# A change to a kernel

A Trainium2 kernel in raw Bass. Each change is traced through the code before it is run; then its result is given, and at the end why.

## The inputs

The reference program's inputs, by name, type and shape:

~~~text
L0_attn_X: float32 [4, 1024, 256]
L0_attn_Wq: float32 [256, 256]
L0_attn_Wk: float32 [256, 256]
L0_attn_Wv: float32 [256, 256]
L0_attn_Wo: float32 [256, 256]
L0_ffn_SU_ug: float32 [256]
L0_ffn_SU_dp: float32 [1024]
L0_ffn_Wscale_ug: float32 [2048]
L0_ffn_Wscale_dp: float32 [256]
L0_ffn_W_up: float32 [1024, 256]
L0_ffn_W_gate: float32 [1024, 256]
L0_ffn_W_down: float32 [256, 1024]
~~~

## The kernel

This version passes the check below. Parts that the changes do not touch are left out, as marked.

~~~python
import concourse.bass as bass
from concourse import mybir
from contextlib import ExitStack
F32 = mybir.dt.float32
F32R = mybir.dt.float32r
BF16 = mybir.dt.bfloat16
ALU = mybir.AluOpType
ACT = mybir.ActivationFunctionType
AX = mybir.AxisListType
P = 128
B, T, D, H, DH = (4, 1024, 256, 16, 16)
INTER = 1024
SCALE = DH ** (-0.5)
EPS = 1e-05
CH = 512
NTOK = B * T
NCHUNK = NTOK // CH
QC = T // CH
TPC = CH // P
DC = D // P
IB = INTER // P
TB = T // P
HG = 4
NG = H // HG
NU = B * NG
NPAIR = HG // 2
SLOT = 64
ROWS = 3 * DH
IMAGES = 2 * DH
VW = 2 * DH
HALF = DH // 2
# ... lines 32 to 34 left out
LAST = NCHUNK - 1
TILES = []
for i in range(TB):
# ... lines 38 to 67 left out
ORDER = (3, 4, 5, 0, 6, 1, 7, 2)
FFN_ORDER = (4, 0, 1, 2, 3, 5, 6, 7)
# ... lines 70 to 73 left out
for n in range(NEARLY + 1):
    todo = gates_and_ups(n) + downs(n)
    for k, numbers in ((2 * n + 1, (0, 0, 4, 4)), (2 * n + 2, (4, 4, 0, 0)), (2 * n + 3, (4, 4))):
        if k >= NCHUNK:
# ... lines 78 to 91 left out
for k in range(NCHUNK):
    for place, turn in enumerate((('Q', k), ('K', k), ('X', k + 1), ('V', k))):
        sequence += [turn] if turn != ('X', NCHUNK) else []
# ... lines 95 to 117 left out
LATE_HALVES = ((PV_BANK, slice(0, CH // 2)), (5, slice(CH // 2, CH)))
END = round_of(NU - 1, 0)
FIN = ((LAST - 1, slice(0, CH)), (LAST, slice(0, CH // 2)), (LAST, slice(CH // 2, CH)))
CHAIN = [{'load': -3, 'recip': -2, 'keep': -1, 'spread': 0, 'scale': 1, 'high': 2, 'low': 2, 'more': 3, 'piece': 5,
          'sum': 5, 'out': 6},
         {'load': 5, 'recip': 6, 'keep': 7, 'spread': 8, 'scale': 9, 'high': 10, 'low': 10, 'more': 11, 'piece': 12,
# ... lines 124 to 129 left out
for what, later in (('load', -2), ('recip', -1), ('keep', -1), ('spread', 0), ('scale', 1), ('high', 2), ('low', 2)):
    chain_at[END + later, what] = LAST - 1
for what, later in (('load', 1), ('recip', 1), ('keep', 2), ('spread', 2), ('scale', 2), ('high', 3), ('low', 3)):
    chain_at[END + later, what] = LAST
groups_of = lambda ch: NG - 1 if ch >= LAST - 1 else NG
rows_of = lambda ch, o: HG * DH * min(NG // DC, groups_of(ch) - NG // DC * o)
# ... lines 136 to 158 left out
for n in range(NEARLY, NCHUNK):
    todo += [j for j in left_over if j[0] != 'down'] if n == NEARLY else gates_and_ups(n)
    turns = [('turn', n + 1, d) for d in range(DC)] if n + 1 < NCHUNK else []
# ... lines 162 to 230 left out
        for late, to in ((late_act, acts), (late_dve, dves)):
# ... lines 232 to 314 left out
    give(('divide', LAST, m), PAIR_B[m - 1:m])
for o in range(DC):
    bank_of['piece', LAST, o, 1] = PAIR_A[o]
    give(('piece', LAST, o, 1), (PAIR_A[o],))
    bank_of['piece', LAST, o, 2] = LATE_HALVES[o][0]
HID_AT = 16512
WUG_AT = 69248
NA, NUP = (3, 2)
QK_LOADS = 8
class Shared:
    def __init__(self, nc, ctx):
        sb = lambda name, shape, dt=F32: ctx.enter_context(nc.sbuf_tensor(name, shape, dt))
        sem = lambda name: ctx.enter_context(nc.semaphore(name))
        self.raw = sb('raw', [P, 2 * IB * CH])
        self.hid_hi = nc.alloc_sbuf_tensor_at('hid_hi', [P, IB, CH], F32R, offset=HID_AT)
        self.hid_lo = nc.alloc_sbuf_tensor_at('hid_lo', [P, IB, CH], F32R, offset=HID_AT + 4 * IB * CH)
        self.ident = sb('ident', [P, P])
        self.tri = sb('tri', [P, CH])
        self.one_hot = sb('one_hot', [P, 2 * P], BF16)
        self.mask = sb('mask', [P, 2 * P], BF16)
        self.q_s = [sb('q_s0', [P, QC, NPAIR, CH], F32R)]
        self.k_s = [sb('k_s0', [P, QC, NPAIR, CH], F32R)]
        self.wug_hi = sb('wug_hi', [P, DC, 2 * INTER], F32R)
        self.wug_lo = sb('wug_lo', [P, DC, 2 * INTER], F32R)
        self.late = nc.alloc_sbuf_tensor_at('late', [P, 5 * DC, CH], F32, offset=WUG_AT)
        self.wd_hi = sb('wd_hi', [P, IB, D], F32R)
        self.wd_lo = sb('wd_lo', [P, IB, D], F32R)
        self.xh = sb('xh1', [P, DC, CH], F32R)
        self.xl = sb('xl1', [P, DC, CH], F32R)
        self.a_sb = sb('a_sb', [P, NA, CH])
        self.u_sb = sb('u_sb', [P, NUP, CH])
        self.y_sb = sb('y_sb', [P, DC, CH])
        self.half_gate = sb('half_gate', [P, IB])
        self.half_both = sb('half_both', [P, IB])
# ... lines 349 to 354 stand in the diff
        self.gate_ok, self.up_ok, self.t_ok, self.a_ok, self.u_ok = (
            sem('gate_ok'), sem('up_ok'), sem('t_ok'), sem('a_ok'), sem('u_ok'))
        self.hid_ok, self.hh_ok, self.hl_ok, self.down_ok = (sem('hid_ok'), sem('hh_ok'), sem('hl_ok'), sem('down_ok'))
        self.ty_ok, self.y_ok = (sem('ty_ok'), sem('y_ok'))
        self.y_out = [sem(f'y_out{o}') for o in range(DC)]
def load_qk(eng, scr, q, k, v, half, done):
    b, g = divmod(v, NG)
    for which, dst, lead, tail in ((0, q, DH, 0), (1, k, 0, IMAGES)):
        for e in range(2):
            for row, n in ((SLOT * e + lead, IMAGES), (SLOT * e + tail, DH)):
                src = scr['qk'][which, b, half, 0:n, g, e, :, :]
                eng.dma_start(dst[row:row + n, half, :, :].bitcast(F32), src).then_inc(done, 16)
def ffn_features(pe, ps, sh, bank, ib, first_col, done):
    cols = slice(first_col + ib * P, first_col + (ib + 1) * P)
    terms = [(w, a, d) for d in range(DC)
             for w, a in ((sh.wug_hi, sh.xh), (sh.wug_hi, sh.xl), (sh.wug_lo, sh.xh))]
    for m, (w, a, d) in enumerate(terms):
        last = pe.matmul(ps[:, bank, :], w[:, d, cols], a[:, d, :], start=m == 0, stop=m == len(terms) - 1)
    last.then_inc(done, 1)
def ffn_down(pe, ps, sh, bank, n, o, q):
    per = IB // QUARTERS
    pe.wait_ge(sh.hl_ok, nth_hid(n, per * (q + 1)))
    cols = slice(o * P, (o + 1) * P)
# ... lines 378 to 382 left out
def gate_tanh(act, ps, sh, bank, n, ib):
# ... lines 384 to 387 left out
    act.activation(sh.a_sb[:, m % NA, :], ps[:, bank, :], ACT.Tanh, scale=sh.half_gate[:, ib:ib + 1]).then_inc(sh.t_ok, 1)
def take_up(act, ps, sh, bank, n, ib):
# ... lines 390 to 393 left out
    act.mul(sh.u_sb[:, m % NUP, :], ps[:, bank, :], sh.half_both[:, ib:ib + 1]).then_inc(sh.u_ok, 1)
def outer_tanh(act, ps, sh, bank, n, o):
# ... lines 396 to 398 left out
    act.activation(sh.y_sb[:, o, :], ps[:, bank, :], ACT.Tanh, scale=sh.half_down[:, o:o + 1]).then_inc(sh.ty_ok, 1)
# ... lines 400 to 426 left out
def first_block(nc, ps, io, scr, sh):
# ... lines 428 to 430 left out
    with ctx:
        sb = lambda name, shape, dt=F32: ctx.enter_context(nc.sbuf_tensor(name, shape, dt))
        sem = lambda name: ctx.enter_context(nc.semaphore(name))
# ... lines 434 to 444 left out
        wqkv = sb('wqkv_raw', [P, DC, 3 * D])
        wqkv_hi = sb('wqkv_hi', [P, DC, 3 * D], F32R)
        wqkv_lo = sb('wqkv_lo', [P, DC, 3 * D], F32R)
        wd = sh.raw[:, 0:2 * IB * D].rearrange('p (s i n) -> p s i n', s=2, i=IB)
        wug = sh.raw[:, 2 * IB * D:].rearrange('p (s d n) -> p s d n', s=NUG, d=DC)
        x_sb = sb('x_sb', [P, 2, TPC, D])
# ... lines 451 to 459 left out
        v_st = sb('v_st', [P, 2, NG, 2, HG * DH])
# ... lines 461 to 466 left out
        ones_ok, ident_ok, ones_set = (sem('ones_ok'), sem('ident_ok'), sem('ones_set'))
# ... lines 468 to 479 left out
        halves = (slice(0, TPC // 2), slice(TPC // 2, TPC))
# ... lines 481 to 487 left out
        def _(eng):
            def load_table(half):
                cols = slice(half * CH, (half + 1) * CH)
                eng.dma_start(table[:, :, cols], io['table'][:, :, cols]).then_inc(table_in[half], 16)
            def store_kinds(k, which):
                b, half = divmod(ORDER[k], QC)
                for n in range(4):
                    if n == 0:
                        eng.wait_ge(kind_hi_ok[which], k + 1)
                    if n == 2:
                        eng.wait_ge(kind_lo_ok[which], k + 1)
                    dst = scr['qk'][which, b, half, n * HALF:(n + 1) * HALF, :, :, :, :]
                    eng.dma_start(dst.rearrange('r g e x t -> (r g e x) t'),
                                  kinds[which][:, n, :].bitcast(F32)).then_inc(sh.qk_out[which], 16)
# ... lines 502 to 520 left out
            for k in range(NCHUNK):
                if k:
                    store_kinds(k - 1, 1)
                if k + 2 < NCHUNK:
# ... lines 525 to 527 left out
                if k == 6:
                    eng.wait_ge(ones_set, 1)
                    for which in range(2):
                        eng.wait_ge(sh.qk_out[which], 16 * 4 * 6)
                    for half in range(QC):
                        load_qk(eng, scr, sh.q_s[0], sh.k_s[0], 0, half, sh.qk_in[0][half])
# ... lines 534 to 542 left out
        def _(pool):
# ... lines 544 to 549 left out
            def rotate(c, which):
                pool.wait_ge(turned, 2 * c + which + 1)
                r = rot[which]
                pool.tensor_tensor(r[:, 0, 0, :], r[:, 0, 0, :], r[:, 0, 1, :], op=ALU.subtract)
                pool.tensor_tensor(r[:, 1, 0, :], r[:, 1, 0, :], r[:, 1, 1, :], op=ALU.add).then_inc(rot_ok[which], 1)
            def queries_low(c):
                pool.wait_ge(kind_hi_ok[0], c + 1)
                pool.wait_ge(rot_ok[0], c + 1)
                pool.tensor_tensor(kinds[0][:, 2:4, :], rot[0][:, :, 0, :], kinds[0][:, 0:2, :].bitcast(F32),
                                   op=ALU.subtract).then_inc(kind_lo_ok[0], 1)
            def fold_down(stage):
                step = 1 << stage
                pool.wait_ge(d_in, 16)
                if stage:
                    pool.wait_ge(d_fold, stage)
                src, dst = (wd[:, i].rearrange('p (a two b) n -> p a two b n', two=2, b=step)
                            for i in (stage % 2, 1 - stage % 2))
                for o, op in ((0, ALU.add), (1, ALU.subtract)):
# ... lines 568 to 573 stand in the diff
            pool.memset(sh.tri[:, :], 0.0).then_inc(ones_ok, 1)
            pool.wait_ge(ones_ok, 1)
            pool.affine_select(out=sh.ident[:, :], in_=sh.ident[:, :], compare_op=ALU.not_equal, fill=1.0, base=0,
                               pattern=[[-1, P]], channel_multiplier=1).then_inc(ident_ok, 1)
            pool.affine_select(out=sh.tri[:, CH - P:CH], in_=sh.tri[:, CH - P:CH], compare_op=ALU.is_ge, fill=NEG,
                               base=0, pattern=[[-1, P]], channel_multiplier=1)
            rsqrt(0)
            pool.affine_select(out=sh.mask[:, :], in_=sh.mask[:, :], compare_op=ALU.is_ge, fill=NEG, base=SLOT,
                               pattern=[[-1, 2 * P]], channel_multiplier=1)
            pool.affine_select(out=sh.one_hot[:, :], in_=sh.one_hot[:, :], compare_op=ALU.not_equal, fill=1.0, base=SLOT,
                               pattern=[[-1, 2 * P]], channel_multiplier=1)
            pool.wait_ge(wq_hi, 2)
            pool.tensor_tensor(wqkv_lo[:, :, 2 * D:], wqkv[:, :, 2 * D:], wqkv_hi[:, :, 2 * D:].bitcast(F32),
                               op=ALU.subtract).then_inc(wv_ok, 1)
            rsqrt(1)
# ... lines 589 to 591 left out
            for k in range(NCHUNK):
                for place in range(PLACES):
                    if place == 0:
                        rotate(k, 0)
                    if place == 2 and k + 2 < NCHUNK:
# ... lines 597 to 608 left out
                if k == 2:
                    pool.memset(sh.q_s[0][:, :, :, :].bitcast(F32), 0.0)
                    pool.memset(sh.k_s[0][:, :, :, :].bitcast(F32), 1.0).then_inc(ones_set, 1)
        @block.tensor
        def _(pe):
# ... lines 614 to 632 left out
            def transposes(c):
# ... lines 634 to 636 left out
                for d in range(DC):
                    for t in range(TPC):
                        last = pe.transpose(ps[:, bank + d, t * P:(t + 1) * P], x_sb[:, c % 2, t, d * P:(d + 1) * P],
                                            sh.ident[:, :])
                last.then_inc(xt_ok, 1)
            def features(c, which):
                turn = ('QK'[which], c)
# ... lines 644 to 646 left out
                for o in range(DC):
                    cols = slice((2 * which + o) * P, (2 * which + o + 1) * P)
# ... lines 649 to 654 left out
            def values(c):
# ... lines 656 to 658 left out
                for n in range(2):
                    for t in range(2):
                        tok = slice((2 * n + t) * P, (2 * n + t + 1) * P)
                        terms = [(a, w, d) for d in range(DC)
                                 for a, w in ((xh[par], wqkv_hi), (xh[par], wqkv_lo), (xl[par], wqkv_hi))]
                        for m, (a, w, d) in enumerate(terms):
                            last = pe.matmul(ps[:, bank + n, t * D:(t + 1) * D], a[:, d, tok], w[:, d, 2 * D:],
# ... lines 666 to 708 left out
            for k in range(NCHUNK):
# ... lines 710 to 720 left out
                if k + 1 < NCHUNK:
# ... lines 722 to 731 left out
        def _(act):
            def normalise(c):
                act.wait_ge(x_in[c % 2], 32 * (c // 2 + 1))
                act.wait_ge(centred, c + 1)
                for t in range(TPC):
                    last = act.activation(x_sb[:, c % 2, t, :], x_sb[:, c % 2, t, :], ACT.Identity,
                                          bias=sh.shift_x[:, ORDER[c], t:t + 1],
                                          scale=sh.rstd[:, ORDER[c], t:t + 1])
                last.then_inc(xn_ok, 1)
            def take_xh(c):
# ... lines 742 to 748 left out
                act.copy(xh[c % 2][:, :, :], ps[:, bank:bank + 2, :]).then_inc(xh_ok, 1)
            def kinds_high(c, which):
                act.wait_ge(rot_ok[which], c + 1)
                if c:
                    act.wait_ge(sh.qk_out[which], 16 * 4 * c)
                act.copy(kinds[which][:, 0:2, :], rot[which][:, :, 0, :]).then_inc(kind_hi_ok[which], 1)
            def take_v(c, n):
# ... lines 756 to 758 left out
                act.copy(v_st[:, n], ps[:, pair_at['V', c] + n, :].rearrange(
                    'p (t g n) -> p g t n', t=2, g=NG)).then_inc(v_taken, 1)
            def weights_high(i):
# ... lines 762 to 764 left out
                if i < NUG:
                    for o in range(DC):
                        cols = slice(UG_PARTS[i] * PART, (UG_PARTS[i] + 1) * PART)
                        last = act.mul(sh.wug_hi[:, o, cols], ps[:, bank + o, :], su_ug_s[:, o:o + 1])
                else:
                    for k in range(4):
                        ib = 4 * (i - NUG) + k
                        last = act.mul(sh.wd_hi[:, ib, :], ps[:, bank + k // 2, k % 2 * D:(k % 2 + 1) * D],
# ... lines 773 to 777 left out
            act.dma_start(wqkv[:, :, 0:2 * D], src[:, :, 0:2 * D]).then_inc(qkv_in[0], 16)
            act.dma_start(wqkv[:, :, 2 * D:], src[:, :, 2 * D:]).then_inc(qkv_in[1], 16)
            act.dma_start(wd[:, 0], io['wd'].rearrange('(c p) n -> p c n', p=P)).then_inc(d_in, 16)
            act.wait_ge(zeros_ok, 1)
            act.copy(table_set[:, :], zeros[:, 0:1])
            normalise(0)
            act.wait_ge(qkv_in[0], 16)
            act.copy(wqkv_hi[:, :, 0:2 * D], wqkv[:, :, 0:2 * D]).then_inc(wq_hi, 1)
# ... lines 786 to 789 left out
            act.copy(wqkv_hi[:, :, 2 * D:], wqkv[:, :, 2 * D:]).then_inc(wq_hi, 1)
# ... lines 791 to 793 left out
            def hidden_high(n, ib):
# ... lines 795 to 797 left out
                act.copy(sh.hid_hi[:, ib, :], sh.a_sb[:, nth_hid(n, ib) % NA, :]).then_inc(sh.hh_ok, 1)
# ... lines 799 to 811 left out
            for k in range(NCHUNK):
                if k:
                    kinds_high(k - 1, 1)
                if k + 1 < NCHUNK:
# ... lines 816 to 820 left out
                if k + 1 < NCHUNK:
# ... lines 822 to 830 left out
        def _(dve):
# ... lines 832 to 852 left out
            def turn(c, which):
                bank = pair_at['QK'[which], c]
                half = ORDER[c] % QC
                pos = slice(half * CH, (half + 1) * CH)
                dve.wait_ge(table_in[half], 16)
                dve.wait_ge(qk_ok, 2 * c + which + 1)
                if c:
                    dve.wait_ge(kind_lo_ok[which], c)
                dve.tensor_tensor(rot[which][:, 0], ps[:, bank:bank + 2, :], table[:, 0:2, pos], op=ALU.mult)
                dve.tensor_tensor(rot[which][:, 1], ps[:, bank:bank + 2, :], table[:, 1:3, pos],
                                  op=ALU.mult).then_inc(turned, 1)
            def kinds_low(c, which):
                dve.wait_ge(kind_hi_ok[which], c + 1)
                dve.tensor_tensor(kinds[which][:, 2:4, :], rot[which][:, :, 0, :], kinds[which][:, 0:2, :].bitcast(F32),
                                  op=ALU.subtract).then_inc(kind_lo_ok[which], 1)
# ... lines 868 to 873 left out
            def weights_low(i):
                bank = pair_at['W', i]
                dve.wait_ge(w_hi, i + 1)
                if i < NUG:
                    for o in range(DC):
                        cols = slice(UG_PARTS[i] * PART, (UG_PARTS[i] + 1) * PART)
                        last = dve.scalar_tensor_tensor(sh.wug_lo[:, o, cols], ps[:, bank + o, :], su_ug_s[:, o:o + 1],
                                                        sh.wug_hi[:, o, cols].bitcast(F32), ALU.mult, ALU.subtract)
                else:
                    for k in range(4):
                        ib = 4 * (i - NUG) + k
                        last = dve.scalar_tensor_tensor(sh.wd_lo[:, ib, :], ps[:, bank + k // 2, k % 2 * D:(k % 2 + 1) * D],
# ... lines 886 to 888 left out
            def weights_rest():
                dve.wait_ge(wq_hi, 1)
                dve.tensor_tensor(wqkv_lo[:, :, 0:2 * D], wqkv[:, :, 0:2 * D], wqkv_hi[:, :, 0:2 * D].bitcast(F32),
# ... lines 892 to 905 left out
            dve.tensor_scalar_mul(su_ug_s[:, :], su_ug[:, :], float(D) ** (-0.5)).then_inc(scale_ok, 1)
# ... lines 907 to 918 left out
            for k in range(NCHUNK):
# ... lines 920 to 925 left out
                if k + 1 < NCHUNK:
                    take_xl(k + 1)
                if k + 2 < NCHUNK:
# ... lines 929 to 937 left out
def second_block(nc, ps, io, scr, sh):
# ... lines 939 to 942 left out
    with ctx:
        sb = lambda name, shape, dt=F32: ctx.enter_context(nc.sbuf_tensor(name, shape, dt))
        sem = lambda name: ctx.enter_context(nc.semaphore(name))
        q_s = sh.q_s + [sb('q_s1', [P, QC, NPAIR, CH], F32R)]
        k_s = sh.k_s + [sb('k_s1', [P, QC, NPAIR, CH], F32R)]
        v_raw = sb('v_raw', [P, TB, HG * DH])
        v_ones = [sb(f'v_ones{i}', [P, TB, HG, VW]) for i in range(2)]
        wo_hi = sb('wo_hi', [P, DC, D], F32R)
        wo_lo = sb('wo_lo', [P, DC, D], F32R)
        shift = sb('shift', [HG * TPC, 2, QC, P], F32R)
        mx = sb('mx', [P, 2, 3, HG, TPC])
        mx_high = sb('mx_high', [P, 2, HG, TPC])
        probs = sb('probs', [P, 2, NPAIR, 2, CH])
        o_raw = [sb(f'o_raw{c}', [P, CH]) for c in range(QC)]
        x_sb = sb('x_ffn', [P, TPC, D])
# ... lines 958 to 964 left out
        wo = res[:, :, 0:D]
        wo_end = res[:, 0, D:2 * D]
        end_hi = sb('end_hi', [P, D], F32R)
        end_lo = sb('end_lo', [P, D], F32R)
        to_rows = sb('to_rows', [P, P])
        fin_hi, fin_lo = (q_s[0][:, half, :, :] for half in range(2))
        late = lambda m: sh.late[:, DC * m:DC * (m + 1), :]
        weights_low = sh.wug_lo[:, :, :].rearrange('p d (s n) -> p (d s) n', n=CH)
        spread_of = lambda ch: late(2) if ch == LAST else spread[:, :, :]
        heads_of = lambda ch: late(3) if ch == LAST else late(4) if ch == LAST - 1 else o_in[:, :, :]
        high_of = lambda ch: weights_low[:, DC:2 * DC, :] if ch == LAST else o_hi[:, :, :]
        low_of = lambda ch: weights_low[:, 2 * DC:3 * DC, :] if ch == LAST else o_lo[:, :, :]
        rest = sh.late[:, 0:2 * DC, :].rearrange('p (s o) n -> p s o n', s=2)
        gate_of = lambda ch, o: (sh.y_sb[:, o, :] if ch == LAST else rest[:, 0, o, :] if ch == LAST - 1
                                 else spread[:, o, :])
        x_of = lambda ch, o: (rest[:, 1, o, :] if ch == LAST
                              else x_sb[:, 2 * o:2 * o + 2, :].rearrange('p t d -> p (t d)') if ch == LAST - 1
                              else o_in[:, o, :])
# ... lines 983 to 989 stand in the diff
        scored, exp_ok, cut, pv_ok, o_taken = (
            sem('scored'), sem('exp_ok'), sem('cut'), sem('pv_ok'), sem('o_taken'))
        v_in, v_set = (sem('v_in'), sem('v_set'))
        o_out = [[sem(f'o_out{c}{i}') for i in range(2)] for c in range(QC)]
        x_in, xn_ok, xt_ok, xh_ok, xl_ok = (sem('xb_in'), sem('xbn_ok'), sem('xbt_ok'), sem('xbh_ok'), sem('xbl_ok'))
        sums_in, heads_in, spread_in, more_in, inv_out = (
            [sem(f'{name}{i}') for i in range(2)] for name in ('sums_in', 'heads_in', 'spread_in', 'more_in', 'inv_out'))
        inv_ok, scaled, high, low = (sem('inv_ok'), sem('scaled'), sem('o_high'), sem('o_low'))
        early_low = sem('early_low')
        piece_ok, gated_ok, res_ok = (sem('piece_ok'), sem('gated_ok'), sem('res_ok'))
        res_out = [sem(f'res_out{o}') for o in range(DC)]
        zero_ok, end_in, rows_ok, rest_in = (sem('zero_ok'), sem('end_in'), sem('rows_ok'), sem('rest_in'))
        sums_ok, inverted, divided, fin_high, fin_low = (
            sem('sums_ok'), sem('inverted'), sem('divided'), sem('fin_high'), sem('fin_low'))
        last_ok = [sem(f'last_ok{i}') for i in range(2)]
        block = ctx.enter_context(nc.Block())
        ups = lambda z: sorted([j for j, at in pool_round.items() if at == z], key=lambda j: nth_hid(*j[1:])) if z >= 0 else [
            j for j in jobs_in(LAST, PLACES - 1) if j[0] == 'up']
        nth_x = lambda n: n - NEARLY - 1
        def heads_stored(eng, u, c):
            b, g = divmod(u, NG)
            eng.wait_ge(o_out[c][b % 2], 16 * (NG * (b // 2) + g + 1))
        end_bank = lambda m, o: bank_of['piece', LAST, o, m] if m else bank_of['piece', LAST - 1, o]
        def add_last_x(eng, m, o):
            cols = FIN[m][1]
            eng.wait_ge(gated_ok, DC * (LAST + m - 1) + o + 1)
            eng.wait_ge(rest_in, 48)
            eng.tensor_tensor(res_of(LAST, o)[:, cols], res_of(LAST, o)[:, cols], x_of(LAST, o)[:, cols],
                              op=ALU.add).then_inc(last_ok[m - 1], 1)
        @block.sync
        def _(eng):
            def load_unit(v, half):
# ... lines 1022 to 1027 stand in the diff
                b, g = divmod(v, NG)
                eng.dma_start(v_raw[:, :, :], scr['v'][b, g]).then_inc(v_in, 16)
            def load_rows(v, c):
                eng.wait_ge(shift_ok, QC * v + c + 1)
                for e in range(2):
                    row = SLOT * e + ROWS
                    heads = slice(NPAIR * TPC * e, NPAIR * TPC * (e + 1))
                    eng.dma_start(q_s[v % 2][row:row + 1, c, :, :].bitcast(F32),
                                  shift[heads, v % 2, c, :].bitcast(F32)).then_inc(row_in[c][v % 2], 16)
            def store_heads(u, c):
                b, g = divmod(u, NG)
                eng.wait_ge(o_taken, QC * u + c + 1)
                eng.dma_start(scr['heads'][QC * b + c, g], o_raw[c][:, :]).then_inc(o_out[c][b % 2], 16)
            def load_x(n):
                if nth_x(n):
                    eng.wait_ge(xt_ok, DC * nth_x(n))
                eng.dma_start(x_sb[:, :, :], x_d[FFN_ORDER[n]]).then_inc(x_in, 16)
            def load_heads(ch):
# ... lines 1046 to 1048 left out
                heads = scr['heads'][ch, 0:n].rearrange('g (h r) n -> g h r n', h=HG)
                if ch >= LAST - 1:
                    eng.wait_ge(sh.gate_ok, IB * NCHUNK)
                    eng.wait_ge(sh.up_ok, IB * NCHUNK)
                elif ch:
                    eng.wait_ge(res_ok, DC * ch)
                src = heads[:, :, DH, :].rearrange('g h (k n) -> (g h) k n', n=SUMS)
                eng.dma_start(sums[0:n * P // NG, ch % 2], src).then_inc(sums_in[ch % 2], 16)
                for o in range(DC):
                    src = heads[NG // DC * o:min(NG // DC * (o + 1), n), :, 0:DH, :].rearrange('g h r n -> (g h) r n')
                    eng.dma_start(heads_of(ch)[0:rows_of(ch, o), o, :], src).then_inc(heads_in[ch % 2], 16)
            def keep_inverse(ch):
                eng.wait_ge(inv_ok, ch + 1)
                n = groups_of(ch)
                eng.dma_start(scr['inv'][ch, 0:HG * n].rearrange('h (k n) -> (h k) n', n=SUMS),
                              inverse[0:n * P // NG, ch % 2]).then_inc(inv_out[ch % 2], 16)
            def spread_inverse(ch):
# ... lines 1066 to 1068 left out
                for o in range(DC):
                    heads = rows_of(ch, o) // DH
                    src = scr['inv'][ch, H // DC * o:H // DC * o + heads, :].rearrange('h (one n) -> h one n', one=1)
                    eng.dma_start(spread_of(ch)[0:rows_of(ch, o), o, :],
                                  src.to_broadcast([heads, DH, CH])).then_inc(spread_in[ch % 2], 16)
            def load_rest():
                eng.wait_ge(sh.gate_ok, IB * NCHUNK)
                eng.wait_ge(sh.up_ok, IB * NCHUNK)
# ... lines 1077 to 1085 left out
                for o in range(DC):
                    eng.wait_ge(sh.y_out[o], 16 * (NTH_FFN[ch] + 1))
                eng.dma_start(spread_of(ch), scr['gate'][ch].rearrange('o p n -> p o n')).then_inc(more_in[ch % 2], 16)
                eng.dma_start(heads_of(ch), xt_d[ch]).then_inc(more_in[ch % 2], 16)
            def store_out(ch, o):
                eng.wait_ge(res_ok, DC * ch + o + 1)
                eng.dma_start(out_d[ch, o], res_of(ch, o)).then_inc(res_out[o], 16)
            def store_last(m, o):
                eng.wait_ge(last_ok[m - 1], o + 1)
                cols = FIN[m][1]
                eng.dma_start(out_d[LAST, o][:, cols], res_of(LAST, o)[:, cols]).then_inc(res_out[o], 16)
            load_x(NEARLY + 1)
            for which in range(2):
                eng.wait_ge(sh.qk_out[which], 16 * 4 * NCHUNK)
                eng.wait_ge(sh.v_out[which], 16 * NCHUNK)
# ... lines 1101 to 1107 stand in the diff
                    load_unit(v, 1)
                if r == 1:
                    if 2 <= v < NU:
                        store_heads(v - 2, 1)
                    if v < NU:
                        load_v(v)
                if z == 0:
                    eng.dma_start(wo, io['wo'].rearrange('(c p) n -> p c n', p=P)).then_inc(wo_in, 16)
                if z == 1:
                    eng.wait_ge(zero_ok, 1)
                    for h in range(HG):
                        row = DH * (HG * (NG - 1) + h)
                        eng.dma_start(wo_end[VW * h:VW * h + DH, :], io['wo'][row:row + DH, :]).then_inc(end_in, 16)
                if r == 2 and 1 <= v < NU:
                    store_heads(v - 1, 0)
# ... lines 1123 to 1148 left out
                for n in range(NEARLY + 2, NCHUNK):
# ... lines 1150 to 1156 left out
            for o in range(DC):
                eng.wait_ge(res_out[o], 16 * (NCHUNK + 1))
        @block.gpsimd
        def _(pool):
            def cut_ahead(u, s, p):
                if not diagonal(s):
                    return
                pool.wait_ge(exp_ok, NPAIR * nth_step(u, s) + p + 1)
                n = len(STEPS[s][1])
                if n == 1:
                    part = probs[:, nth_step(u, s) % 2, p, :, 0:P]
                    pattern = [[0, 2], [1, P]]
                else:
                    part = probs[:, nth_step(u, s) % 2, p].rearrange('p e (x n) -> p e x n', x=n)[:, :, :, 0:P]
                    pattern = [[0, 2], [0, n], [1, P]]
                pool.affine_select(out=part, in_=part, compare_op=ALU.is_ge, fill=0.0, base=0, pattern=pattern,
                                   channel_multiplier=-1).then_inc(cut, 1)
            def hidden_high(n, ib):
                wait_hidden(pool, sh, n, ib)
# ... lines 1176 to 1181 stand in the diff
                                 v_raw[:, :, :].rearrange('p t (h d) -> p t h d', d=DH)).then_inc(v_set, 1)
            def scale_heads(ch):
                pool.wait_ge(heads_in[ch % 2], 16 * DC * (ch // 2 + 1))
                pool.wait_ge(spread_in[ch % 2], 16 * DC * (ch // 2 + 1))
                for rows, o in parts_of(ch):
                    last = pool.tensor_tensor(heads_of(ch)[rows, o], heads_of(ch)[rows, o], spread_of(ch)[rows, o],
                                              op=ALU.mult)
                last.then_inc(scaled, 1)
            def low_part(ch):
                pool.wait_ge(high, ch + 1)
                pool.wait_ge(scaled, ch + 1)
                for rows, o in parts_of(ch):
                    last = pool.tensor_tensor(low_of(ch)[rows, o], heads_of(ch)[rows, o],
                                              high_of(ch)[rows, o].bitcast(F32), op=ALU.subtract)
                last.then_inc(low, 1)
            def add_x(ch, o):
                pool.wait_ge(gated_ok, DC * ch + o + 1)
                if ch == LAST - 1:
                    pool.wait_ge(rest_in, 48)
# ... lines 1201 to 1215 stand in the diff
                if now:
                    for p in range(NPAIR):
                        cut_ahead(*now, p)
                for j in ups(z - 1):
                    hidden(pool, sh, *j[1:])
                    if z - 1 >= NR - 1:
                        hidden_high(*j[1:])
                if now:
# ... lines 1224 to 1231 stand in the diff
                    take_values(v)
                if at(z, 'low') is not None and at(z, 'low') < LAST - 1:
                    low_part(at(z, 'low'))
                if at(z, 'scale') is not None and at(z, 'scale') < LAST:
                    scale_heads(at(z, 'scale'))
                if at(z, 'sum') is not None:
                    for o in range(DC):
                        add_x(at(z, 'sum'), o)
            for o in range(DC):
                add_x(LAST - 1, o)
            pool.wait_ge(fin_high, 2)
            pool.wait_ge(divided, 2)
            pool.tensor_tensor(fin_lo[:, LAST % QC, FIN[1][1]], o_raw[LAST % QC][:, FIN[1][1]],
                               fin_hi[:, LAST % QC, FIN[1][1]].bitcast(F32), op=ALU.subtract).then_inc(early_low, 1)
            for o in range(DC):
                add_last_x(pool, 1, o)
        @block.tensor
        def _(pe):
# ... lines 1250 to 1269 left out
            def max_tile(v, k):
                i, part, w, pairs = TILES[k]
                banks = pair_of['tile', v, k]
                q, keys = (q_s[v % 2], k_s[v % 2])
# ... lines 1274 to 1277 left out
                for n, p in enumerate(pairs):
                    for e in range(2):
                        rows = slice(SLOT * e, SLOT * e + ROWS)
                        last = pe.matmul(ps[:, banks[e], n * w:(n + 1) * w],
                                         q[rows, i // TPC, p, i % TPC * P:(i % TPC + 1) * P],
                                         keys[rows, part, p, 0:w], start=n == 0, stop=not masked)
                if masked:
                    for late in range(2):
                        for e in range(2):
                            rows = slice(SLOT * e, SLOT * (e + 1))
                            cols = slice(SLOT * (e + 1 - late), SLOT * (e + 1 - late) + P)
                            out = ps[:, banks[e], 0:2 * w].rearrange('p (x k) -> p x k', x=2)[:, :, w - P:w]
                            rhs = sh.mask[rows, cols].rearrange('p (one k) -> p one k', one=1).to_broadcast([SLOT, 2, P])
                            last = pe.matmul(out, sh.one_hot[rows, cols], rhs, start=False, stop=late == 1)
                last.then_inc(tile_ok, 1)
            def scores(u, s, p):
                c, js = STEPS[s]
# ... lines 1295 to 1300 stand in the diff
                        rows = slice(SLOT * e, SLOT * (e + 1))
                        last = pe.matmul(ps[:, banks[e], col:col + w],
                                         k_s[u % 2][rows, j // TPC, p, j % TPC * P:(j % TPC + 1) * P],
                                         q_s[u % 2][rows, c, p, q0:CH], start=True, stop=True)
                last.then_inc(scored, 1)
            def weigh(u, s):
                c, js = STEPS[s]
                pe.wait_ge(exp_ok, NPAIR * (nth_step(u, s) + 1))
                if diagonal(s):
                    pe.wait_ge(cut, NPAIR * (NDIAG * u + DIAG_TO[s]))
                if s == 0:
                    pe.wait_ge(v_set, u + 1)
                if js[0] == 0 and QC * u + c:
                    pe.wait_ge(o_taken, QC * u + c)
                in_halves = u == NU - 1 and c == QC - 1
                if in_halves and js[0] == 0:
                    wait_banks(('late heads', u, c))
                for j, col, q0, w in key_blocks(s):
                    for bank, queries in LATE_HALVES if in_halves else ((PV_BANK, slice(0, CH)),):
                        lo = max(q0, queries.start)
                        ends = min(TPC * c + queries.stop // P, TB) - 1
                        for h in range(HG if lo < queries.stop else 0):
                            last = pe.matmul(ps[VW * h:VW * (h + 1), bank, lo:queries.stop], v_ones[u % 2][:, j, h, :],
# ... lines 1324 to 1327 left out
            def rows_up(v, c):
# ... lines 1329 to 1334 left out
                pe.transpose(ps[0:TPC * HG, bank_of['rows', v, c], 0:P], m.rearrange('p h t -> p (h t)'),
                             sh.ident[:, :]).then_inc(mt_ok, 1)
            def turn_x(n, d):
                wait_banks(('turn', n, d))
                pe.wait_ge(xn_ok, TPC * (nth_x(n) + 1))
                for t in range(TPC):
                    last = pe.transpose(ps[:, bank_of['turn', n, d], t * P:(t + 1) * P], x_sb[:, t, d * P:(d + 1) * P],
                                        sh.ident[:, :])
                last.then_inc(xt_ok, 1)
            def piece(ch, o, m=0):
                turn, queries = (('piece', ch, o, m), FIN[m][1]) if ch == LAST else (('piece', ch, o), slice(0, CH))
# ... lines 1346 to 1351 left out
                if ch == 0:
                    pe.wait_ge(wo_ok, 1)
                cols = slice(o * P, (o + 1) * P)
# ... lines 1355 to 1357 left out
                for n, (w, a, d) in enumerate(terms):
                    rows = slice(0, rows_of(ch, d))
# ... lines 1360 to 1363 left out
            def end_piece(m, o):
# ... lines 1365 to 1371 left out
                cols = slice(o * P, (o + 1) * P)
# ... lines 1373 to 1377 left out
            def sums_to_rows(m):
# ... lines 1379 to 1381 left out
                pe.wait_ge(rows_ok, 1)
                pe.matmul(ps[:, bank_of['divide', ch, m], queries], to_rows[:, :], o_raw[ch % QC][:, queries], start=True,
# ... lines 1384 to 1430 left out
        def _(act):
            def exponentials(u, s, p):
# ... lines 1433 to 1437 left out
                bank = pair_of['scores', u, s, p][0]
                act.activation(probs[:, n % 2, p, :, 0:w], ps[:, bank:bank + 2, 0:w], ACT.Exp,
                               scale=SCALE).then_inc(exp_ok, 1)
            def take_shift(v, c):
                act.wait_ge(mt_ok, QC * v + c + 1)
                if v >= 2:
                    act.wait_ge(row_in[c][v % 2], 32 * (v // 2))
                act.mul(shift[:, v % 2, c, :], ps[0:TPC * HG, bank_of['rows', v, c], 0:P], -1.0).then_inc(shift_ok, 1)
            def normalise(n, t):
                if t == 0:
                    act.wait_ge(x_in, 16 * (nth_x(n) + 1))
                act.activation(x_sb[:, t, :], x_sb[:, t, :], ACT.Identity, bias=sh.shift_x[:, FFN_ORDER[n], t:t + 1],
                               scale=sh.rstd[:, FFN_ORDER[n], t:t + 1]).then_inc(xn_ok, 1)
            def normalise_at(z):
                for n in range(NEARLY + 1, NCHUNK):
# ... lines 1453 to 1458 stand in the diff
                act.wait_ge(sh.up_ok, IB * n)
                act.copy(sh.xh[:, d, :], ps[:, bank_of['turn', n, d], :]).then_inc(xh_ok, 1)
            def hidden_high(n, ib):
                wait_hidden(act, sh, n, ib)
                act.copy(sh.hid_hi[:, ib, :], sh.a_sb[:, nth_hid(n, ib) % NA, :]).then_inc(sh.hh_ok, 1)
            def take_last_heads(m):
                act.wait_ge(pv_ok, NS * NU - 2 + m)
                bank, queries = LATE_HALVES[m - 1]
                if m == 1:
                    heads_stored(act, NU - 2, 1)
                act.copy(o_raw[1][:, queries], ps[:, bank, queries]).then_inc(o_taken, 1)
            def take_heads(u, c):
                act.wait_ge(pv_ok, NS * u + (C0_STEPS if c == 0 else NS))
                if u:
                    heads_stored(act, u - 1, c)
                act.copy(o_raw[c][:, :], ps[:, PV_BANK, :]).then_inc(o_taken, 1)
            def high_part(ch):
                act.wait_ge(scaled, ch + 1)
                act.copy(high_of(ch), heads_of(ch)).then_inc(high, 1)
            def end_high(m):
                ch, queries = FIN[m]
                act.wait_ge(divided, m + 1)
                act.copy(fin_hi[:, ch % QC, queries], o_raw[ch % QC][:, queries]).then_inc(fin_high, 1)
# ... lines 1482 to 1494 left out
            for z in range(NROUND):
                u, r = (z // NR - 1, z % NR)
                now = steps_at(z)
                if z < NR:
                    normalise_at(z)
                    for j in ups(z - 1):
                        hidden_high(*j[1:])
                n_scores = 0
                for m, what in enumerate(act_of[z]):
                    if what[0] == 'scores':
                        exponentials(*what[1:])
                        n_scores += 1
                        if n_scores == 2 and at(z, 'high') is not None and at(z, 'high') < LAST - 1:
                            high_part(at(z, 'high'))
                    elif what[0] == 'heads':
# ... lines 1510 to 1515 stand in the diff
                    act.wait_ge(end_in, 16 * HG)
                    act.copy(end_hi[:, :], wo_end).then_inc(wo_high, 1)
                if z >= NR:
                    normalise_at(z)
            for m in (1, 2):
                take_last_heads(m)
            for m in (1, 2):
                end_high(m)
        @block.vector
        def _(dve):
            def read_tile(v, k):
                i, part, w, pairs = TILES[k]
                banks = pair_of['tile', v, k]
                kind = 0 if i < TPC else 1 + part
                if k == 0 and v >= 2:
# ... lines 1531 to 1553 left out
            def invert(ch):
# ... lines 1555 to 1557 left out
                rows = slice(0, groups_of(ch) * P // NG)
# ... lines 1559 to 1569 left out
            def gate_last(m, o):
# ... lines 1571 to 1573 left out
                dve.wait_ge(sh.y_ok, DC * NCHUNK)
# ... lines 1575 to 1626 left out
                    gated_part(dve, ps, sh, bank_of[j], n, m)
                elif kind == 'down' and ends_turn(j):
                    outer_gate(dve, ps, sh, bank_of['down', n, m], n, m)
                elif kind == 'piece' and n < LAST - 1:
                    gate_piece(n, m)
                elif kind == 'divide':
                    divide(0)
            for z in range(NROUND):
                if z == END + 2:
                    take_heads()
                    high_part(LAST - 1)
                    invert(LAST)
                    low_part(LAST - 1)
                for n, what in enumerate(dve_of[z]):
                    if what[0] == 'tile':
# ... lines 1642 to 1651 stand in the diff
                    dve.tensor_tensor(end_lo[:, :], wo_end, end_hi[:, :].bitcast(F32), op=ALU.subtract).then_inc(wo_ok, 1)
                if at(z, 'recip') is not None and at(z, 'recip') < LAST:
                    invert(at(z, 'recip'))
                if z == END + 3:
                    end_high(0)
                    end_low(0)
                    scale_heads(LAST)
                    high_part(LAST)
                    low_part(LAST)
            for o in range(DC):
                gate_piece(LAST - 1, o)
            divide(1)
            divide(2)
            end_low(2)
            for m in (1, 2):
# ... lines 1667 to 1670 left out
def build(nc, io):
    scr = {
        'qk': nc.dram_tensor('scr_qk', (2, B, QC, IMAGES, NG, 2, NPAIR, CH), F32).ap(),
        'v': nc.dram_tensor('scr_v', (B, NG, P, TB, HG * DH), F32).ap(),
        'gate': nc.dram_tensor('scr_gate', (NCHUNK, DC, P, CH), F32).ap(),
        'heads': nc.dram_tensor('scr_heads', (NCHUNK, NG, P, CH), F32).ap(),
        'inv': nc.dram_tensor('scr_inv', (NCHUNK, H, CH), F32).ap(),
# ... lines 1678 to 1683 left out
def kernel(L0_attn_X, L0_attn_Wq, L0_attn_Wk, L0_attn_Wv, L0_attn_Wo, L0_ffn_SU_ug, L0_ffn_SU_dp, L0_ffn_Wscale_ug,
# ... lines 1685 to 1690 left out
    x = lay(L0_attn_X).reshape(NTOK, D)
# ... lines 1692 to 1694 left out
    theta = np.float32(10000.0) ** (np.float32(-2.0) * np.arange(DH // 2, dtype=np.float32) / np.float32(DH))
    angles = np.arange(T, dtype=np.float32)[:, None] * theta[None, :].astype(np.float32)
    cos, sin = (np.tile(f(angles).astype(np.float32).T, (H, 1)) for f in (np.cos, np.sin))
    order = np.arange(P).reshape(NG, NPAIR, 2, DH // 2).transpose(3, 0, 2, 1).ravel()
# ... lines 1699 to 1715 left out
    io['out'] = nc.dram_tensor('out_t', (D, NTOK), F32, kind='ExternalOutput').ap()
    build(nc, io)
    r = run_bass_kernel_spmd(nc, [{'in_' + n: a for n, a in arrays.items()}], core_ids=[0])
    return np.ascontiguousarray(r.results[0]['out_t'].T).reshape(B, T, D)
~~~

## The check

Each version is built for the chip and then run in the instruction-level simulator with its race detector on. The run must end, and the outputs must be finite and agree with the reference within bounds. A version can fail by a data race, a semaphore race, a deadlock, NaN or inf, wrong values, a read of memory that it has not written, or a refusal by the build. The simulator fills memory that was never written with NaN and refuses most reads of bytes that still belong to an earlier tile.

## Change 1, to the kernel above

~~~diff
--- before.py
+++ after.py
@@ -349,6 +349,7 @@
         self.half_down = sb('half_down', [P, DC])
         self.rstd = sb('rstd', [P, NCHUNK, TPC])
         self.shift_x = sb('shift_x', [P, NCHUNK, TPC])
+        self.one = sb('one', [P, 1])
         self.qk_out = [sem(f'qk_out{i}') for i in range(2)]
         self.v_out = [sem(f'v_out{i}') for i in range(2)]
         self.qk_in = [[sem(f'qk_in{i}{h}') for h in range(QC)] for i in range(2)]
@@ -568,6 +569,7 @@
                     last = pool.tensor_tensor(dst[:, :, o], src[:, :, 0], src[:, :, 1], op=op)
                 last.then_inc(d_fold, 1)
             pool.memset(minus_half[:, :], -0.5)
+            pool.memset(sh.one[:, :], 1.0)
             pool.memset(sh.ident[:, :], 0.0)
             pool.memset(sh.one_hot[:, :], 0.0)
             pool.memset(sh.mask[:, :], 0.0)
@@ -983,7 +985,7 @@
         res_of = lambda ch, o: spread[:, o, :] if ch == LAST else res[:, o, :]
         parts_of = lambda ch: ([(slice(0, P), slice(0, DC))] if ch < LAST - 1
                                else [(slice(0, rows_of(ch, o)), slice(o, o + 1)) for o in range(DC)])
-        ones_set, wo_in, wo_high, wo_ok = (sem('ones1_set'), sem('wo_in'), sem('wo_high'), sem('wo_ok'))
+        ones_in, ones_set, wo_in, wo_high, wo_ok = (sem('ones1_in'), sem('v_ones_set'), sem('wo_in'), sem('wo_high'), sem('wo_ok'))
         row_in = [[sem(f'row_in{c}{i}') for i in range(2)] for c in range(QC)]
         tile_ok, tile_read, high_ok, mt_ok, shift_ok = (
             sem('tile_ok'), sem('tile_read'), sem('high_ok'), sem('mt_ok'), sem('shift_ok'))
@@ -1022,6 +1024,14 @@
                 if v >= 2:
                     eng.wait_ge(scored, NPAIR * nth_step(v - 2, 6 if half == 0 else NS - 1) + NPAIR)
                 load_qk(eng, scr, q_s[v % 2], k_s[v % 2], v, half, sh.qk_in[v % 2][half])
+            def copy_unused_rows():
+                for e in range(2):
+                    q_rows = slice(SLOT * e + ROWS + 1, SLOT * (e + 1))
+                    k_rows = slice(SLOT * e + ROWS, SLOT * (e + 1))
+                    eng.dma_start(q_s[1][q_rows, :, :, :].bitcast(F32),
+                                  q_s[0][q_rows, :, :, :].bitcast(F32)).then_inc(ones_in, 16)
+                    eng.dma_start(k_s[1][k_rows, :, :, :].bitcast(F32),
+                                  k_s[0][k_rows, :, :, :].bitcast(F32)).then_inc(ones_in, 16)
             def load_v(v):
                 if v:
                     eng.wait_ge(v_set, v)
@@ -1101,7 +1111,7 @@
             for z in range(NROUND):
                 v, r = divmod(z, NR)
                 if z == 1:
-                    eng.wait_ge(ones_set, 1)
+                    copy_unused_rows()
                     for half in range(QC):
                         load_unit(1, half)
                 if r == 0 and 2 <= v < NU:
@@ -1176,6 +1186,8 @@
                 pool.tensor_copy(sh.hid_hi[:, ib, :], sh.a_sb[:, nth_hid(n, ib) % NA, :]).then_inc(sh.hh_ok, 1)
             def take_values(v):
                 pool.wait_ge(v_in, 16 * (v + 1))
+                if v == 0:
+                    pool.wait_ge(ones_set, 1)
                 if v >= 2:
                     pool.wait_ge(pv_ok, NS * (v - 1))
                 pool.tensor_copy(v_ones[v % 2][:, :, :, 0:DH],
@@ -1201,15 +1213,6 @@
                 else:
                     pool.wait_ge(more_in[ch % 2], 32 * (ch // 2 + 1))
                 pool.tensor_tensor(res[:, o, :], res[:, o, :], x_of(ch, o), op=ALU.add).then_inc(res_ok, 1)
-            def constants():
-                for i in range(2):
-                    pool.memset(v_ones[i][:, :, :, :], 1.0)
-                for which in range(2):
-                    pool.wait_ge(sh.qk_out[which], 16 * 4 * NCHUNK)
-                pool.memset(wo_end, 0.0).then_inc(zero_ok, 1)
-                of_head = sh.ident[:, :].rearrange('p (h r) -> p h r', r=VW)[:, :, DH:DH + 1]
-                pool.tensor_copy(to_rows[:, :].rearrange('p (h r) -> p h r', r=VW),
-                                 of_head.to_broadcast([P, HG, VW])).then_inc(rows_ok, 1)
             for z in range(NROUND):
                 v, r = divmod(z, NR)
                 now = steps_at(z)
@@ -1224,8 +1227,6 @@
                     cut_ahead(now[0], now[1] + 1, 0)
                 for j in ups(z - 1):
                     hidden_low(pool, sh, *j[1:])
-                if z == 0:
-                    constants()
                 if now:
                     cut_ahead(now[0], now[1] + 1, 1)
                 if r == 2 and v < NU:
@@ -1295,6 +1296,8 @@
                 banks = pair_of['scores', u, s, p]
                 if p == 0 and s in (0, C0_STEPS):
                     pe.wait_ge(row_in[c][u % 2], 32 * (u // 2 + 1))
+                if u == 1 and s == 0 and p == 0:
+                    pe.wait_ge(ones_in, 64)
                 wait_banks(('scores', u, s, p))
                 for j, col, q0, w in key_blocks(s):
                     for e in range(2):
@@ -1453,6 +1456,18 @@
                     for t in range(TPC):
                         if z == max(1, job_round['turn', n, 0] - TPC + t):
                             normalise(n, t)
+            def constants():
+                every = sh.ident[:, :].rearrange('p (one n) -> p one n', one=1)
+                for i in range(2):
+                    last = act.activation(v_ones[i][:, :, :, :].rearrange('p t h d -> p t (h d)'),
+                                          every.to_broadcast([P, TB, P]), ACT.Identity, bias=sh.one[:, :], scale=0.0)
+                last.then_inc(ones_set, 1)
+                for which in range(2):
+                    act.wait_ge(sh.qk_out[which], 16 * 4 * NCHUNK)
+                act.mul(wo_end.rearrange('p (t n) -> p t n', n=P), every.to_broadcast([P, D // P, P]), 0.0).then_inc(zero_ok, 1)
+                of_head = sh.ident[:, :].rearrange('p (h r) -> p h r', r=VW)[:, :, DH:DH + 1]
+                act.copy(to_rows[:, :].rearrange('p (h r) -> p h r', r=VW),
+                         of_head.to_broadcast([P, HG, VW])).then_inc(rows_ok, 1)
             def take_xh(n, d):
                 act.wait_ge(xt_ok, DC * nth_x(n) + d + 1)
                 act.wait_ge(sh.gate_ok, IB * n)
@@ -1510,6 +1525,8 @@
                         take_heads(*what[1:])
                     else:
                         job(what)
+                if z == 0:
+                    constants()
                 if z == NR:
                     act.wait_ge(wo_in, 16)
                     act.copy(wo_hi[:, :, :], wo)
@@ -1642,10 +1659,6 @@
                         read_tile(*what[1:])
                     else:
                         job(what)
-                    if z == 0 and n == 1:
-                        dve.memset(q_s[1][:, :, :, :].bitcast(F32), 0.0)
-                    if z == 0 and n == 3:
-                        dve.memset(k_s[1][:, :, :, :].bitcast(F32), 1.0).then_inc(ones_set, 1)
                 if z == NR:
                     dve.wait_ge(wo_high, 1)
                     dve.tensor_tensor(wo_lo[:, :, :], wo, wo_hi[:, :, :].bitcast(F32), op=ALU.subtract)
~~~

### Trace

1. The hunks in order:
- `Shared` gains `one`, [P, 1] F32, allocated after `shift_x`.
- First block, Pool: `memset(sh.one, 1.0)` before the `ident` memset.
- Semaphores: `ones_in` is new, and `ones_set` is named `v_ones_set`.
- Sync: `copy_unused_rows` makes four SBUF copies from `q_s[0]`, `k_s[0]` into `q_s[1]`, `k_s[1]`. At z == 1 it replaces `wait_ge(ones_set, 1)`.
- Pool: `take_values(0)` waits `ones_set`. `constants()` and its call leave Pool.
- PE: scores (1, 0, 0) wait `ones_in` >= 64.
- ACT: `constants()` fills `v_ones`, `wo_end`, `to_rows`, called at the end of z == 0.
- DVE: both memsets of `q_s[1]` and `k_s[1]` go.

2. Space and fixed addresses. `HID_AT` and `WUG_AT` are constants, so does `one` move what lies under them? `raw` takes 2*8*512*4 = 32768 bytes, and `hid_hi` plus `hid_lo` take 2*16384 = 32768, so `raw` spans 16512 to 49280. Then `ident` 512, `tri` 2048, `one_hot` 512, `mask` 512, `q_s0` 8192 and `k_s0` 8192 give 69248, which is `WUG_AT`. `one` is allocated far later, so both aliases hold. The shared region ends near 141256 and grows by 4 bytes or one allocation unit. Both blocks' private tensors shift alike. Their full sums depend on omitted allocations, so no total can be formed, and the growth is tiny.

3. Who writes `sh.one` before ACT reads it? Pool writes it in the first block, ahead of the `tri` memset that increments `ones_ok` and ahead of all later Pool work. ACT reads it inside the second `nc.Block`. `sh.ident` and `sh.mask` cross the same block boundary, written by Pool and read by PE. ACT constants therefore read 1.0, in a 128-partition [P, 1] operand in SBUF, a legal pointer bias.

4. Coverage of `q_s[1]` without the memset. `ROWS` = 48 and `SLOT` = 64. `load_qk` for q writes images to 16..47 and 16 rows to 0..15. For k it writes images to 0..31 and the tail to 32..47. With e = 1 these are 64..111. `load_rows` writes rows 48 and 112 of q. The copy takes q rows 49..63 and 113..127, and k rows 48..63 and 112..127. Together every one of the 128 partitions in both tensors is written. `max_tile` reads only `SLOT*e` to `SLOT*e+ROWS`, which `load_qk` supplies. `scores` reads all 64 rows.

5. Are the copied values right? `q_s[0]` was memset to 0.0 and `k_s[0]` to 1.0 in the first block at k == 2. Rows 49..63 of q remain 0. Rows 48..63 of k remain 1, because no load reaches row 48 of k. Row 48 of the product is shift times 1, and rows 49..63 add 0 times 1. This equals the old contents.

6. Ordering of the copy's source. Sync itself executed `eng.wait_ge(ones_set, 1)` at k == 6 of the first block, and that increment sits on the `k_s` memset after the `q_s` one on Pool. Could `load_rows(0, c)` or a later `load_unit(2)` write while the copy reads? They touch row 48 or 112 of q and rows 0..47 or 64..111, never the copied partitions. The access patterns keep partitions in dimension 0, as the Trainium skill demands of DMA in "DMA: Bandwidth & Descriptors". The source closes.

7. Ordering of the copy's destination. Memory of `q_s[1]` belonged to first-block tensors. Sync waits `qk_out` >= 16*4*8 = 512 and `v_out` >= 128 on each semaphore before its loop, so the copies start after the reads of the first block's `kinds` and `v_st` stores. The removed DVE memsets had no such wait, so the new order is stronger. The four copies and the `load_qk` writes are disjoint in partitions, so no order between them is needed.

8. The PE wait. Each copy increments by 16: e = 0 gives 32, e = 1 gives 64. The wait for 64 is thus met only when all four have landed, with no other incrementer of `ones_in` printed. Later units 3, 5 and so on reuse the rows, and PE is past the wait. First trip u = 0 uses `q_s[0]` and needs none. Could p = 1 of s = 0 precede p = 0? The schedule lines are omitted; the same hunk's `row_in` wait is also placed at p == 0, s == 0, and PE executes in order.

9. Old `wait_ge(ones_set, 1)` on sync protected the unit-1 loads from the DVE memset. Both sides vanish together, so the load has nothing to race with.

10. `v_ones` on ACT. Output is `[P, 8, 128]` from (h d) = 4*32, contiguous. Input is `ident` [P, 1, 128] broadcast to [P, 8, 128]. The value is 0.0*ident + 1 = 1 for finite ident. Each tile is fully written. `ones_set` rises once, on the second activation; ACT is strict FIFO by "TensorE: Matmul & The Clock Gate", and the second completes behind the first. Pool waits at `take_values(0)` in z == 2, then overwrites columns 0..15 of each head. `take_values(1)` follows in Pool order, covering `v_ones[1]`. PE reads after `v_set`, so columns 16..31 are reached through the chain ACT, Pool, PE.

11. Could the early `v_ones` write hit an in-flight first-block store? ACT writes without waiting for `qk_out` or `v_out`, exactly the unordered region Pool had. By sizes it starts at about shared end + 8192 + 8192 + 2048 = 18432 bytes, spanning 8192. `wqkv_raw` is 2*768*4 = 6144 and its two companions bring 18432, then `x_sb` 8192, behind omitted tensors. Those printed buffers are not store sources. The full position of `kinds` and `v_st` is not printed; both blocks shift together, so the relative overlap is unchanged by `one`.

12. `wo_end` is `res[:, 0, 256:512]`, viewed as [P, 2, 128], with the input broadcast to [P, 2, 128], times 0.0. ACT waits both `qk_out` semaphores at 512 first, as Pool did. Sync's concurrent `wo` DMA writes columns 0..255, which is disjoint. `zero_ok` = 1 releases the four 32-row-spaced `end_in` loads, and the z == NR copy of `wo_end` waits 64. `to_rows` keeps the same shape [P, 4, 32], then `rows_ok`.

13. Does moving the wait to ACT make a cycle? ACT blocks after its z == 0 jobs on `qk_out`, raised by DMAs issued in the first block. Sync at z == 1 issues copies and loads, then waits `zero_ok`, which depends only on ACT's z == 0. Unit 1's loads are issued before that wait, and unit 0's shifts are ACT or PE work with no printed need of sync's z == 1. Pool's wait at z == 2 is behind the same ACT call. No loop appears.

14. Weighing. The riskiest new access is PE reading the copied rows of `q_s[1]` and `k_s[1]`; `pe.wait_ge(ones_in, 64)` closes it, with the source ordered by sync's own first-block wait. Small residues are the omitted placement of store buffers, the SBUF total and the order of scores. Nothing found leads to a failure, so a pass is forecast.

Verdict before the run: it passes the check (chance of passing: 86 in 100).

### Result

The version passed the check. It also gave the right result on a Trainium2 chip.

## Why change 1 passed

A near version read memory that it had not written, or went out of bounds:

~~~text
RuntimeError: Attempt to read data for sbuf tensor k_s0 (id: 15) accessed memory that's potentially conflicting with
  - late_51 (line 340, 
~~~

From that version to this one:

~~~diff
--- before.py
+++ after.py
@@ -331,5 +331,4 @@
         self.ident = sb('ident', [P, P])
         self.tri = sb('tri', [P, CH])
-        self.one = sb('one', [P, 1])
         self.one_hot = sb('one_hot', [P, 2 * P], BF16)
         self.mask = sb('mask', [P, 2 * P], BF16)
@@ -351,4 +350,5 @@
         self.rstd = sb('rstd', [P, NCHUNK, TPC])
         self.shift_x = sb('shift_x', [P, NCHUNK, TPC])
+        self.one = sb('one', [P, 1])
         self.qk_out = [sem(f'qk_out{i}') for i in range(2)]
         self.v_out = [sem(f'v_out{i}') for i in range(2)]
~~~

The easiest place to break was the address map. `late` is placed at the fixed `WUG_AT` = 69248, while `raw`, `ident` and what follows are allocated in order. In the passing version `raw` runs from 16512 to 49280. `ident` 512, `tri` 2048, `one_hot` 512, `mask` 512, `q_s0` 8192 and `k_s0` 8192 bytes add 19968, so `k_s0` ends exactly at 69248, where `late` starts. The line `self.one = sb('one', [P, 1])` stands after `shift_x`, behind every shared buffer that a fixed offset depends on, so it moves none of them.

The near version put that same line between `tri` and `one_hot`. At least 4 bytes pushed `one_hot`, `mask`, `q_s0` and `k_s0` up, so the tail of `k_s0` crossed 69248 into `late`. The message names this pair: a read of `k_s0` "potentially conflicting with" `late_51`. Which instruction read is not shown. The deciding rule comes from the code: a fixed-offset tensor that has to start where the buffers allocated in order before it end needs an unchanged total of sizes before it, unless its constant is changed too. The message confirms it. The near version on a chip is not run.

The replaced fill also holds: the four copies cover the rows that `load_qk` and `load_rows` skip, and `pe.wait_ge(ones_in, 64)` needs all four copies complete.

The trace in hindsight. Step 2 decided it: its sum to 69248 and "`one` is allocated far later, so both aliases hold" are exactly what separates this version from the near one. Recounted, the shared end of 141256 before `one`, without padding, is right too. Step 7's "belonged to first-block tensors", step 11's placement of the stores' buffers and step 8's order of scores rested on left-out lines. Step 14 named the PE read of copied rows as riskiest, while the fault shown nearby lay in step 2's matter. The pass settles, for the simulator, the left-open space total, store overlap and score order; the chip run shows a right result but does not by itself prove that no race exists.

To carry over. When a change adds a buffer to a class that also places tensors with `alloc_sbuf_tensor_at` at constant offsets, add up in bytes every allocation before each constant and check where the new line stands in that order.
